# A change to a kernel

A Trainium2 kernel in raw Bass for eight cores. Each change is traced through the code before it is run; then its result is given, and at the end why.

## The inputs

From the reference program:

~~~python
kernel_name = 'mk_prb_d1_jaxref_1024_f0a4fb'
~~~

The reference program's inputs, by name, type and shape, before any split over the cores:

~~~text
L0_attn_x: float32 [2, 8192, 1024]
L0_attn_norm1_scale: float32 [1024]
L0_attn_norm2_scale: float32 [1024]
L0_attn_w_qkv: float32 [1024, 3072]
L0_attn_w_out: float32 [1024, 1024]
L0_attn_w_gate: float32 [1024, 1024]
L0_attn_b_gate: float32 [1024]
L0_attn_pos_bias: float32 [44, 16]
L0_attn_w_ffn_gate: float32 [1024, 2816]
L0_attn_w_ffn_up: float32 [1024, 2816]
L0_attn_w_ffn_down: float32 [2816, 1024]
L0_attn_offsets: int32 [44]
L0_ffn_w1_w: float32 [4096, 1024]
L0_ffn_w1_s: float32 [4096]
L0_ffn_w2_w: float32 [4096, 1024]
L0_ffn_w2_s: float32 [4096]
L0_ffn_h1_w: float32 [4096, 4096]
L0_ffn_h1_s: float32 [4096]
L0_ffn_h2_w: float32 [4096, 4096]
L0_ffn_h2_s: float32 [4096]
L0_ffn_w3_w: float32 [1024, 4096]
L0_ffn_w3_s: float32 [1024]
~~~

## The kernel

This version passes the check below. Parts that the changes do not touch are left out, as marked.

~~~python
from contextlib import ExitStack
import numpy as np
import ml_dtypes
import concourse.bass as bass
import concourse.mybir as mybir
from concourse.bass_utils import run_bass_kernel_spmd
F32 = mybir.dt.float32
BF16 = mybir.dt.bfloat16
AF = mybir.ActivationFunctionType
ALU = mybir.AluOpType
AX = mybir.AxisListType
BF = ml_dtypes.bfloat16
D = 1024
H = 16
NCORES = 8
OWN = 2048
FFA = 2816
FFH = 4096
QT_N = OWN // 128
NEG = -1.0e30
FORMS = ("B11", "B21", "B22", "T1", "T2", "T3", "T4")
ORDER = ("B11", "T1", "T2", "T3", "B21", "T4", "B22")
T_AT = {"T1": 1, "T3": 2, "T2": 3, "T4": 4}
QUARTER = {"A11": 0, "A12": 1, "A21": 2, "A22": 3}
DENSE = 128
GL = 384
C_G1, C_G2, C_S1, C_S2, C_H1, C_H2, C_S3, C_CV, C_TOK, C_TB, C_N = 0, 8, 16, 48, 80, 112, 144, 152, 156, 172, 173
def _runs(positions):
    runs = []
    i, n = 0, len(positions)
    while i < n:
        j = i + 1
        step = positions[j] - positions[i] if j < n else 1
        while j < n and positions[j] - positions[j - 1] == step:
            j += 1
        runs.append((i, step, j - i))
        i = j
    return runs
def _split(offsets):
    desc = sorted((int(o) for o in offsets), reverse=True)
    sparse = [o for o in desc if o > DENSE]
    return desc, sparse, [o for o in desc if o <= DENSE]
def build_nc(offsets):
    desc, sparse, dense = _split(offsets)
    NSP = len(sparse)
    assert NSP >= 1 and dense
    HALO = ((max(desc) + 511) // 512) * 512
    TOT = OWN + HALO
    NB = TOT // 512
    HB = HALO // 512
    nc = bass.Bass("TRN2", target_bir_lowering=False)
    def din(name, shape, dt=F32):
        return nc.dram_tensor(name, shape, dt, kind="ExternalInput")
    def dint(name, shape, dt):
        return nc.dram_tensor(name, shape, dt, kind="Internal")
# ... lines 56 to 69 left out
    out_t = nc.dram_tensor("out", [8, 128, OWN], F32, kind="ExternalOutput")
# ... lines 71 to 82 left out
    def sem(name):
        return ctx.enter_context(nc.semaphore(name))
    def sb(stack, name, shape, dt):
        return stack.enter_context(nc.sbuf_tensor(name, shape, dt))
    def ps(stack, name, shape, dt=F32):
        return stack.enter_context(nc.psum_tensor(name, shape, dt))
# ... lines 89 to 99 left out
    def cst(c, n=1):
        return s_cst[:, c:c + n]
# ... lines 102 to 201 left out
    R = [s_R0, s_R1]
# ... lines 203 to 217 left out
    p_S = ps(sp2, "p_S", [128, 1024])
    p_av = ps(sp2, "p_av", [128, 512])
    p_T = ps(sp2, "p_T", [128, 1024], BF16)
    sp2.close()
    p_o = [ps(sp1, f"p_o{i}", [128, 512]) for i in range(2)]
    p_sr = [ps(sp1, f"p_sr{i}", [128, 512]) for i in range(2)]
    sp1.close()
    pA, pB = p_f[0][:, 0:512], p_f[0][:, 512:1024]
    pXY = [p_f[1][:, 0:512], p_f[1][:, 512:1024]]
    q_cst, q_x, q_wm = sem("q_cst"), [sem(f"q_x{i}") for i in range(2)], [sem(f"q_wm{i}") for i in range(8)]
    q_bg, q_bsp = sem("q_bg"), sem("q_bsp")
    q_scat, q_gtab, q_grep = sem("q_scat"), sem("q_gtab"), sem("q_grep")
    q_xn = sem("q_xn")
    q_st = [sem(f"q_st{i}") for i in range(2)]
    q_b = [sem(f"q_b{i}") for i in range(9)]
    q_hs = [sem(f"q_hs{i}") for i in range(3)]
    q_xh = sem("q_xh")
    q_spA, q_spB = sem("q_spA"), sem("q_spB")
    q_F = {f: sem(f"q_F{f}") for f in FORMS}
    q_R0 = [sem(f"q_R0{i}") for i in range(4)]
    q_R1 = sem("q_R1")
    q_ksp = [sem(f"q_ksp{i}") for i in range(2)]
    q_qu = [sem(f"q_qu{i}") for i in range(2)]
    q_kv = [sem(f"q_kv{i}") for i in range(4)]
    q_gu = [sem(f"q_gu{i}") for i in range(2)]
    q_tab, q_gd, q_id = sem("q_tab"), sem("q_gd"), sem("q_id")
    q_xx = [sem(f"q_xx{i}") for i in range(2)]
    q_o1 = [sem(f"q_o1{i}") for i in range(2)]
    q_wo, q_gT, q_xnb, q_r1 = sem("q_wo"), [sem(f"q_gT{i}") for i in range(2)], sem("q_xnb"), sem("q_r1")
    q_fl = [sem(f"q_fl{i}") for i in range(2)]
    q_out = [sem(f"q_out{i}") for i in range(2)]
    t_stat, t_gm, t_f, t_h, t_p = sem("t_stat"), sem("t_gm"), sem("t_f"), sem("t_h"), sem("t_p")
    t_qk, t_av, t_o, t_sr = sem("t_qk"), sem("t_av"), sem("t_o"), sem("t_sr")
    t_tr, t_gt, t_pt = sem("t_tr"), sem("t_gt"), sem("t_pt")
    v_init, v_xb, v_var, v_apl, v_ga = sem("v_init"), sem("v_xb"), sem("v_var"), sem("v_apl"), sem("v_ga")
    v_f, v_e, v_s, v_t, v_p = sem("v_f"), sem("v_e"), sem("v_s"), sem("v_t"), sem("v_p")
    v_att, v_fix, v_fin = sem("v_att"), sem("v_fix"), sem("v_fin")
    v_r1, v_xn2, v_pre = sem("v_r1"), sem("v_xn2"), sem("v_pre")
    a_sq, a_m2, a_ln, a_ev, a_sig = sem("a_sq"), sem("a_m2"), sem("a_ln"), sem("a_ev"), sem("a_sig")
    a_f, a_h, a_p, a_psp, a_ex = sem("a_f"), sem("a_h"), sem("a_p"), sem("a_psp"), sem("a_ex")
    a_qk, a_gt, a_pt = sem("a_qk"), sem("a_gt"), sem("a_pt")
    a_rq, a_rr = sem("a_rq"), sem("a_rr")
    def own(b):
        return b >= HB
    apl_end = []
    n = 0
    for b in range(NB):
        n += 12 if own(b) else 10
        apl_end.append(n)
    gm_evac, gm_first = [], []
    na = nv = 0
    for b in range(NB):
        gm_first.append(len(gm_evac))
        for tt in range(4):
            for w in range(4 if own(b) else 2):
                for half in range(2):
                    if w < 3:
                        na += 1
                        gm_evac.append((a_ev, na))
                    else:
                        nv += 1
                        gm_evac.append((v_ga, nv))
    N_GM, N_EV, N_GA = len(gm_evac), na, nv
    def ev_before(b, tt):
        return 16 * min(b, HB) + 24 * max(0, b - HB) + (6 if own(b) else 4) * tt
    def ga_before(b, tt):
        return 8 * max(0, b - HB) + (2 * tt if own(b) else 0)
    NP = 64
    STEPS = []
    for r in range(2):
        STEPS += [("W", r, j) for j in range(16)] + [("H", r, i) for i in range(32)]
    first_point, n_points = [], 0
    for (kind, _, _) in STEPS:
        first_point.append(n_points)
        n_points += 4 if kind == "W" else 5
    NU = QT_N * 4
    base = [u * n_points // NU for u in range(NU)] + [n_points]
    att_v, att_t, att_a, att_s = {}, {}, {}, {}
    def put(table, point, what, u):
        table.setdefault(point, []).append((what, u))
    for u in range(NU):
        if u:
            put(att_v, base[u], "close", u - 1)
            put(att_t, base[u], "values", u - 1)
            put(att_t, base[u] + 3, "gT", u - 1)
            put(att_a, base[u] + 3, "gcopy", u - 1)
            put(att_s, base[u] + 4, "store", u - 1)
        put(att_v, base[u], "prod", u)
        put(att_t, base[u], "qkT", u)
        put(att_a, base[u], "qkcopy", u)
        put(att_t, base[u] + 1, "scores", u)
        put(att_v, base[u] + 1, "sums", u)
        if u + 1 < NU:
            put(att_s, base[u] + 2, "kvload", u + 1)
        put(att_v, base[u] + 2, "soft", u)
        put(att_a, base[u] + 2, "exps", u)
        put(att_v, base[u] + 4, "weigh", u)
        put(att_t, base[u] + 4, "PT", u)
        put(att_a, base[u] + 4, "ptcopy", u)
        put(att_v, base[u] + 5, "total", u)
        if u + 2 < NU:
            put(att_s, base[u] + 6, "load", u + 2)
        if u % 16 == 15 and u + 1 < NU:
            put(att_s, base[u] + 4, "table", u // 16 + 1)
    def n_qk(u):
        return 2 * u + (u + 15) // 16
    NV = 16
    sp_runs = _runs(sparse)
    def tg(r, oc, w):
        return 64 * r + 2 * oc + w + 1
    OFF = (0, 2)
    occ = [[] for _ in range(9)]
    landed = [0] * 9
    b_w12, free_w12, land_w12 = {}, {}, {}
    b_h, free_h, land_h = {}, {}, {}
    xh_blk, xh_free = [], []
    for r in range(2):
        x_blk = [(OFF[r] + 6 + n) % 9 for n in range(3)]
        xh_blk.append(x_blk)
        xh_free.append([occ[b] for b in x_blk])
        for b in x_blk:
            occ[b] = [(t_f, tg(r, 31, 1))]
        for oc in range(32):
            b = OFF[r] + oc % 6
            b_w12[r, oc], free_w12[r, oc] = b, occ[b]
            landed[b] += 16
            land_w12[r, oc] = (q_b[b], landed[b])
            occ[b] = [(t_f, tg(r, oc, 1))]
        for i in range(32):
            g = 32 * r + i
            gone = [("A11", [(t_h, 7 * g + 1), (v_s, 4 * g + 3)]), ("S1", [(t_h, 7 * g + 2), (v_s, 4 * g + 2)]),
                    ("S2", [(t_h, 7 * g + 3), (v_s, 4 * g + 4)]), ("A21", [(t_h, 7 * g + 4)]),
                    ("A22", [(t_h, 7 * g + 6)]), ("A12", [(t_h, 7 * g + 5), (v_s, 4 * g + 4)]),
                    ("S4", [(t_h, 7 * g + 7)])]
            for k, (what, free) in enumerate(gone):
                b = (OFF[r] + 7 * i + k) % 9
                b_h[g, what], free_h[g, what] = b, occ[b]
                if what[0] == "A":
                    landed[b] += 16
                    land_h[g, what] = (q_b[b], landed[b])
                occ[b] = free
    def a_out(g, what):
        last = g % 32 == 15
        return 5 * g + {"P1": 1, "C11": 2, "C22": 4 if last else 3, "C21": 3 if last else 4, "C12": 5}[what]
    def n_t(g):
        return 4 * (32 * (g // 32) + 16 + g % 32)
    spA, spB = {}, {}
    nA = nB = 0
    for g in range(NP):
        if g % 32 != 15:
            nA += 16
        spA[g] = nA
        if g % 32 < 15:
            nB += 16
        spB[g] = nB
    sched = []
    n_slab = 0
    for hf in range(2):
        for oc in range(8):
            sched.append(("w3", hf, oc, n_slab + oc))
        n_slab += 8
    for th in range(2):
        for oc in range(22):
            sched.append(("fg", th, oc, n_slab + oc // 2))
            sched.append(("fu", th, oc, n_slab + oc // 2))
        n_slab += 11
    for oc in range(8):
        for th in range(2):
            sched.append(("fd", th, oc, n_slab + oc))
    n_slab += 8
    evac = []
    na = nv = 0
    for (kind, _, _, _) in sched:
        if kind == "fg":
# ... lines 392 to 400 left out
    def done(kind, f, oc):
        return evac[G_of[(kind, f, oc)]][1]
    def tensor_prog(t):
# ... lines 404 to 451 left out
        def gT(u):
            t.wait_ge(v_fin, 2 * (u + 1))
            t.wait_ge(a_pt, u + 1)
            for c in range(2):
                mm = t.transpose(p_T[:, 768 + c * 128:768 + (c + 1) * 128], s_gd[:, c * 128:(c + 1) * 128], s_id[:, :])
            mm.then_inc(t_gt, 1)
        def scores(u):
            n = u + u // 16 + 1
            t.wait_ge(a_qk, n_qk(u + 1))
            if u:
                t.wait_ge(v_att, NV * (u - 1) + 5)
            for h in range(4):
                r0, ch = (h % 2) * 64, h // 2
                for j in range(2):
                    c0 = (h % 2) * 512 + ch * 256 + j * 128
                    mm = t.matmul(p_S[:, c0:c0 + 128], qT3[r0:r0 + 64, ch, :], kT3[(n - 1 + j) & 1][r0:r0 + 64, ch, :],
                                  start=True, stop=True, tile_position=(r0, 0))
            mm.then_inc(t_qk, 1)
        def PT(u):
            t.wait_ge(a_ex, 4 * (u + 1))
            t.wait_ge(a_qk, n_qk(u + 1))
            if u:
                t.wait_ge(a_gt, u)
            for c in range(8):
                mm = t.transpose(p_T[:, c * 128:(c + 1) * 128], s_P[:, c * 128:(c + 1) * 128], s_id[:, :])
            mm.then_inc(t_pt, 1)
        def values(u):
            n = u + u // 16 + 1
            t.wait_ge(a_pt, u + 1)
            if u:
                t.wait_ge(v_fin, 2 * (u - 1) + 1)
            for h in range(4):
                for j in range(2):
                    mm = t.matmul(p_av[:, h * 64:(h + 1) * 64], PT3[:, 2 * h + j, :],
                                  s_kvt[(n - 1 + j) & 3][:, 256 + h * 64:256 + (h + 1) * 64],
                                  start=(h == 0 and j == 0), stop=(h == 3 and j == 1))
            mm.then_inc(t_av, 1)
        def attend(point):
            for (what, u) in att_t.get(point, ()):
                if what == "qkT":
                    qkT(u)
                elif what == "scores":
                    scores(u)
                elif what == "PT":
                    PT(u)
                elif what == "values":
                    values(u)
                else:
                    gT(u)
        def up(r, oc, w):
            if w == 0:
                t.wait_ge(*land_w12[r, oc])
                if oc:
                    t.wait_ge(a_f, 32 * r + oc)
                elif r:
                    t.wait_ge(a_h, a_out(31, "C11"))
                    t.wait_ge(v_e, 5 * 31 + 4)
            elif oc:
                t.wait_ge(v_f, 2 * (32 * r + oc))
            elif r:
                t.wait_ge(v_e, 5 * 31 + 5)
            wt = blk[b_w12[r, oc]]
            for kc in range(8):
                xh = blk[xh_blk[r][kc // 2]] if kc < 6 else s_stB[:, :]
                for b in range(2):
                    c0 = (kc & 1) * 1024 + b * 512
                    mm = t.matmul(p_f[w][:, b * 512:(b + 1) * 512], wt[:, w * 1024 + kc * 128:w * 1024 + (kc + 1) * 128],
                                  xh[:, c0:c0 + 512], start=(kc == 0), stop=(kc == 7))
            mm.then_inc(t_f, 1)
# ... lines 521 to 535 left out
                        t.wait_ge(a_h, a_out(g - 1, "C" + form[1:]))
                    else:
                        t.wait_ge(v_t, n_t(g - 1) + T_AT[form])
                mm = t.matmul(bank, wt[:, j * 128:(j + 1) * 128], s_F[form][:, j * 512:(j + 1) * 512],
                              start=(start and j == 0), stop=(j == 15), skip_group_check=not start)
            mm.then_inc(t_h, 1)
        def pair(g, s):
            r, i = g // 32, g % 32
            X, Y = pXY[g & 1], pXY[1 - (g & 1)]
            p0 = first_point[s]
            attend(p0)
            t.wait_ge(*land_h[g, "A11"])
            if i:
                t.wait_ge(a_h, a_out(g - 1, "C11"))
            else:
                t.wait_ge(a_f, 32 * (r + 1))
            product(g, pA, "A11", "B11")
            attend(p0 + 1)
            t.wait_ge(v_s, 4 * g + 1)
            if i:
                t.wait_ge(v_e, 5 * (g - 1) + 2)
            else:
                t.wait_ge(v_f, 64 * (r + 1))
            product(g, X, "S1", "T1")
            t.wait_ge(v_s, 4 * g + 2)
            if i:
                t.wait_ge(v_e, 5 * (g - 1) + 4)
            product(g, pB, "S2", "T2")
            attend(p0 + 2)
            t.wait_ge(v_s, 4 * g + 3)
            if i:
                t.wait_ge(v_e, 5 * (g - 1) + 5)
            product(g, Y, "A21", "T3")
            attend(p0 + 3)
            t.wait_ge(*land_h[g, "A12"])
            t.wait_ge(a_h, a_out(g, "P1"))
            product(g, pA, "A12", "B21", start=False)
            t.wait_ge(*land_h[g, "A22"])
            t.wait_ge(v_e, 5 * g + 1)
            product(g, pB, "A22", "T4")
            attend(p0 + 4)
            t.wait_ge(v_s, 4 * g + 4)
            t.wait_ge(v_e, 5 * g + 3)
            product(g, X, "S4", "B22", start=False)
        def out_proj(b):
            t.wait_ge(q_gT[b & 1], 16 * (b // 2 + 1))
            if b == 0:
                t.wait_ge(q_wo, 16)
                t.wait_ge(v_fin, 2 * NU)
                t.wait_ge(a_gt, NU)
            for oc in range(8):
                oi = b * 8 + oc
                if oi >= 2:
                    t.wait_ge(v_r1, oi - 1)
                for kc in range(8):
                    mm = t.matmul(p_o[oi & 1][:, :], wo3[:, kc, oc * 128:(oc + 1) * 128], gT3[b & 1][:, kc, :],
                                  start=(kc == 0), stop=(kc == 7))
                mm.then_inc(t_o, 1)
        def norm2(b):
            t.wait_ge(a_rq, b + 1)
            if b >= 2:
                t.wait_ge(a_rr, 2 * (b - 2) + 1)
            for c in range(8):
                mm = t.matmul(p_sr[b & 1][:, :], s_ones[:, :], rq3[:, c, :], start=(c == 0), stop=(c == 7))
            mm.then_inc(t_sr, 1)
        t.wait_ge(*gm_evac[N_GM - 3])
        t.wait_ge(a_ev, N_EV)
        t.wait_ge(v_ga, N_GA)
        t.wait_ge(q_id, 16)
        for s, (kind, r, i) in enumerate(STEPS):
            if kind == "W":
                if i == 0:
                    t.wait_ge(q_xh, 64 * (r + 1))
                for n in range(4):
                    attend(first_point[s] + n)
                    up(r, 2 * i + n // 2, n & 1)
            else:
                pair(32 * r + i, s)
        values(NU - 1)
        gT(NU - 1)
        for G, (kind, f, oc, sl) in enumerate(sched):
            t.wait_ge(q_hs[(sl + 1) % 3], 16 * (sl // 3 + 1))
            if G == 0:
                t.wait_ge(a_h, a_out(NP - 1, "C11"))
                t.wait_ge(v_e, 5 * (NP - 1) + 4)
            elif G == 1:
                t.wait_ge(v_e, 5 * (NP - 1) + 5)
            else:
                t.wait_ge(*evac[G - 2])
            w = slab[(sl + 1) % 3]
            n_kc, w0 = {"w3": (32, 0), "fg": (8, (oc & 1) * 2048), "fu": (8, (oc & 1) * 2048 + 1024), "fd": (22, 0)}[kind]
            if kind == "fg" and oc == 0:
                t.wait_ge(v_xn2, 16 * (f + 1))
            if kind == "w3" and f == 1 and oc == 0:
                t.wait_ge(q_R1, 16)
            for kc in range(n_kc):
                if kind == "w3" and f == 0 and oc == 0 and kc % 8 == 0:
                    t.wait_ge(q_R0[kc // 8], 16)
                if oc == 0 and kind == "fd" and kc in (0, 21):
                    t.wait_ge(v_p, done("fu", f, 20 if kc == 0 else 21))
                for b in range(2):
                    if kind == "w3":
                        at = (kc // 2) * 2048 + ((1, 0), (2, 3))[kc & 1][b] * 512
                        src = R[f][:, at:at + 512]
                    elif kind == "fd":
                        src = hatt[:, kc, f * 1024 + b * 512:f * 1024 + (b + 1) * 512]
                    else:
                        src = xn23[:, kc, f * 1024 + b * 512:f * 1024 + (b + 1) * 512]
                    mm = t.matmul(p_f[G & 1][:, b * 512:(b + 1) * 512], w[:, w0 + kc * 128:w0 + (kc + 1) * 128], src,
                                  start=(kc == 0), stop=(kc == n_kc - 1))
            mm.then_inc(t_p, 1)
            if kind == "w3" and f == 1:
                (norm2 if oc & 1 else out_proj)(oc // 2)
    def vector_prog(v):
        v.memset(s_gpb[:, :], NEG).then_inc(v_init, 1)
        def cast(b):
            p = b & 1
            v.wait_ge(q_x[p], 16 * (b // 2 + 1))
            if b:
                v.wait_ge(t_stat, b)
            v.tensor_copy(s_xb[:, :], s_x32[p][:, :]).then_inc(v_xb, 1)
        def variance(b):
            v.wait_ge(t_stat, b + 1)
            v.wait_ge(a_m2, b + 1)
            if b:
                v.wait_ge(a_ln, 4 * b)
            v.tensor_sub(s_var[:, :], p_s2[b & 1][:, :], s_m2[:, :]).then_inc(v_var, 1)
            v.wait_ge(v_var, 2 * b + 1)
            v.tensor_scalar_max(s_var[:, :], s_var[:, :], 0.0).then_inc(v_var, 1)
        def center(b):
            p = b & 1
            for hh in range(2):
                cs = slice(4 * hh, 4 * hh + 4)
                v.tensor_sub(x323[p][:, cs, :], x323[p][:, cs, :],
                             p_s1[p][:, :].unsqueeze(1).broadcast_to((128, 4, 512))).then_inc(v_apl, 1)
        def scaled(b):
            p = b & 1
            n0 = apl_end[b - 1] if b else 0
            v.wait_ge(a_ln, 4 * (b + 1))
            if own(b):
                if b > HB:
                    v.wait_ge(q_xn, 16 * (b - HB))
                for hh in range(2):
                    cs = slice(4 * hh, 4 * hh + 4)
                    v.wait_ge(v_apl, n0 + hh + 1)
                    v.tensor_mul(xn3[:, cs, :], x323[p][:, cs, :],
                                 s_rstd[p][:, :].unsqueeze(1).broadcast_to((128, 4, 512))).then_inc(v_apl, 1)
            if b >= 2:
                v.wait_ge(t_gm, gm_first[b - 1])
# ... lines 685 to 690 left out
        def gates(b, tt):
            n0 = ga_before(b, tt)
            for half in range(2):
                v.wait_ge(t_gm, gm_first[b] + 8 * tt + 6 + half + 1)
                if n0 + half >= 2:
                    v.wait_ge(a_sig, n0 + half - 1)
                v.tensor_tensor(s_gt[half][:, :], p_gm[(gm_first[b] + 8 * tt + 6 + half) & 3][:, :],
                                s_bg[:, half * 512:(half + 1) * 512], ALU.add).then_inc(v_ga, 1)
# ... lines 699 to 718 left out
        def prod(u):
            i = u & 1
            if u == 0:
                v.wait_ge(q_bsp, 16)
                v.wait_ge(v_init, 3 + NSP)
            v.wait_ge(q_ksp[i], 16 * len(sp_runs) * (u // 2 + 1))
            v.wait_ge(q_qu[i], 16 * (u // 2 + 1))
            v.tensor_mul(prod3, ksp3[i][:, :, 0:256],
                         s_qu[i][:, :].unsqueeze(1).broadcast_to((128, NSP, 256))).then_inc(v_att, 1)
        def sums(u):
            qt, h4 = u % 16, u // 16
            n0 = NV * u
            v.wait_ge(v_att, n0 + 1)
            v.tensor_reduce(s_ssp[:, :], s_prod[:, :].rearrange("p (n d) -> p n d", d=64),
                            axis=AX.X, op=ALU.add).then_inc(v_att, 1)
            v.wait_ge(v_att, n0 + 2)
            v.tensor_add(ssp3, ssp3, bsp3[:, :, 4 * h4:4 * h4 + 4]).then_inc(v_att, 1)
            v.wait_ge(v_att, n0 + 3)
            v.tensor_add(ssp3, ssp3, mask3[:, qt, :].unsqueeze(2).broadcast_to((128, NSP, 4))).then_inc(v_att, 1)
# ... lines 738 to 759 left out
        def weigh(u):
            i = u & 1
            v.wait_ge(a_psp, u + 1)
            v.tensor_mul(prod4, ksp3[i][:, :, 256:512].rearrange("p o (h d) -> p o h d", h=4),
                         psp3.unsqueeze(3).broadcast_to((128, NSP, 4, 64))).then_inc(v_att, 1)
            v.tensor_reduce(s_ds[:, :], s_psp[:, :].rearrange("p (o h) -> p h o", o=NSP),
                            axis=AX.X, op=ALU.add).then_inc(v_att, 1)
        def total(u):
            n0 = NV * u
            v.wait_ge(v_att, n0 + 11)
# ... lines 770 to 781 left out
        def close(u):
            v.wait_ge(t_av, u + 1)
            v.wait_ge(v_att, NV * (u + 1))
            v.tensor_add(s_acc[:, :], p_av[:, 0:256], s_acc[:, :]).then_inc(v_fin, 1)
            if u:
                v.wait_ge(q_gd, 16 * u)
            v.wait_ge(v_fin, 2 * u + 1)
            v.tensor_mul(s_gd[:, :], s_acc[:, :], s_gr[:, :]).then_inc(v_fin, 1)
        def attend(point):
            for (what, u) in att_v.get(point, ()):
                if what == "prod":
                    prod(u)
                elif what == "sums":
                    sums(u)
                elif what == "soft":
                    soft(u)
                elif what == "weigh":
                    weigh(u)
                elif what == "total":
                    total(u)
                else:
                    close(u)
        def forms(n0, g11, g12, g21, g22, out):
            v.tensor_sub(out["T1"], g12, g11).then_inc(v_t, 1)
            v.tensor_sub(out["T3"], g22, g12).then_inc(v_t, 1)
            v.wait_ge(v_t, n0 + 1)
            v.tensor_sub(out["T2"], g22, out["T1"]).then_inc(v_t, 1)
            v.wait_ge(v_t, n0 + 3)
            v.tensor_sub(out["T4"], g21, out["T2"]).then_inc(v_t, 1)
        def in_place(i):
            return {f: s_F[f][:, i * 512:(i + 1) * 512] for f in FORMS}
        def gated(r, oc):
            v.wait_ge(t_f, tg(r, oc, 1))
            v.wait_ge(a_f, 32 * r + oc + 1)
            if r and oc == 0:
                v.wait_ge(q_spA, spA[31])
            F = in_place(oc // 2)
            for b in range(2):
                dst = F["B2" + "12"[b]] if oc & 1 else (tA["G12"] if b else F["B11"])
                v.scalar_tensor_tensor(dst, p_f[1][:, b * 512:(b + 1) * 512], cst(C_S2 + oc),
                                       si[oc & 1][:, b * 512:(b + 1) * 512], ALU.mult, ALU.mult).then_inc(v_f, 1)
        def forms_up(r, j):
            v.wait_ge(v_f, 2 * (32 * r + 2 * j + 1) + 2)
            F = in_place(j)
            forms(4 * (32 * r + j), F["B11"], tA["G12"], F["B21"], F["B22"], F)
        def forms_h(g):
            i = g % 32
            v.wait_ge(a_h, a_out(g, "C12"))
            if i < 15:
                if i:
                    v.wait_ge(q_spB, spB[g - 1])
                elif g:
                    v.wait_ge(q_spB, spB[g - 1])
                forms(n_t(g), tA["B11"], tA["G12"], tA["B21"], tA["B22"], tB)
            else:
                F = in_place(15)
                forms(n_t(g), F["B11"], tA["G12"], F["B21"], F["B22"], F)
        def release(waits):
            for (q, val) in waits:
                v.wait_ge(q, val)
        def sums_early(g):
            v.wait_ge(*land_h[g, "A21"])
            v.wait_ge(*land_h[g, "A22"])
            release(free_h[g, "S1"])
            v.tensor_add(blk[b_h[g, "S1"]], blk[b_h[g, "A21"]], blk[b_h[g, "A22"]]).then_inc(v_s, 1)
            v.wait_ge(*land_h[g, "A11"])
            release(free_h[g, "S2"])
            v.wait_ge(v_s, 4 * g + 1)
            v.tensor_sub(blk[b_h[g, "S2"]], blk[b_h[g, "S1"]], blk[b_h[g, "A11"]]).then_inc(v_s, 1)
            v.tensor_sub(blk[b_h[g, "A21"]], blk[b_h[g, "A11"]], blk[b_h[g, "A21"]]).then_inc(v_s, 1)
        def sum_late(g):
            v.wait_ge(*land_h[g, "A12"])
            release(free_h[g, "S4"])
            v.wait_ge(v_s, 4 * g + 2)
            v.tensor_sub(blk[b_h[g, "S4"]], blk[b_h[g, "A12"]], blk[b_h[g, "S2"]]).then_inc(v_s, 1)
        def last_out(g):
            v.wait_ge(t_h, 7 * g + 7)
            v.wait_ge(v_e, 5 * g + 3)
            v.tensor_add(t1, pXY[g & 1], t1).then_inc(v_e, 1)
        def pair(g, s):
            r, i = g // 32, g % 32
            X, Y = pXY[g & 1], pXY[1 - (g & 1)]
            p0 = first_point[s]
            if i:
                last_out(g - 1)
            attend(p0)
            if 0 < i <= 16:
                forms_h(g - 1)
            sum_late(g)
            attend(p0 + 1)
            v.wait_ge(t_h, 7 * g + 3)
            v.wait_ge(a_h, a_out(g, "P1"))
            v.tensor_add(t1, pB, t1).then_inc(v_e, 1)
            attend(p0 + 2)
            v.wait_ge(t_h, 7 * g + 4)
            v.wait_ge(v_e, 5 * g + 1)
            if i:
                v.wait_ge(a_h, a_out(g - 1, "C21"))
            v.tensor_add(t2, Y, t1).then_inc(v_e, 1)
            v.wait_ge(v_e, 5 * g + 2)
            if i:
                v.wait_ge(a_h, a_out(g - 1, "C22"))
            v.tensor_add(t3, X, t2).then_inc(v_e, 1)
            attend(p0 + 3)
            if i < 31:
                sums_early(g + 1)
            v.wait_ge(t_h, 7 * g + 6)
            v.tensor_add(t2, pB, t2).then_inc(v_e, 1)
            attend(p0 + 4)
            if i == 31:
                last_out(g)
        def residual(b):
            v.wait_ge(q_xnb, 16 * (b + 1))
            if b:
                v.wait_ge(q_r1, 16 * b)
                v.wait_ge(a_rq, b)
                v.wait_ge(v_xn2, 8 * b)
            for oc in range(8):
                oi = b * 8 + oc
                v.wait_ge(t_o, oi + 1)
                v.tensor_add(r13[:, oc, :], p_o[oi & 1][:, :], xnb3[:, oc, :]).then_inc(v_r1, 1)
        def norm2(b):
            v.wait_ge(a_rr, 2 * (b + 1))
            v.wait_ge(v_r1, 8 * (b + 1))
            for c in range(8):
                v.scalar_tensor_tensor(xn23[:, c, b * 512:(b + 1) * 512], r13[:, c, :], cst(C_G2 + c),
                                       s_rr[b & 1][:, :], ALU.mult, ALU.mult).then_inc(v_xn2, 1)
        def preadd(k):
            i = k & 1
            v.wait_ge(q_fl[i], 32 * (k // 2 + 1))
            v.tensor_add(s_rl[i][:, :], s_rl[i][:, :], s_ol[i][:, :]).then_inc(v_pre, 1)
        for s, (kind, r, i) in enumerate(STEPS):
            if kind == "W":
                for n in range(4):
                    attend(first_point[s] + n)
                    if n & 1:
                        gated(r, 2 * i + n // 2)
                forms_up(r, i)
                if i == 15:
                    sums_early(32 * r)
            else:
                pair(32 * r + i, s)
        close(NU - 1)
        n_w3 = n_fd = 0
        for G, (kind, f, oc, sl) in enumerate(sched):
            if kind == "w3":
                i = n_w3 & 1
                v.wait_ge(t_p, G + 1)
                v.wait_ge(q_xx[i], 16 * (n_w3 // 2 + 1))
                if n_w3 >= 2:
                    v.wait_ge(q_o1[i], 16 * (n_w3 // 2))
                v.scalar_tensor_tensor(s_oo[i][:, :], p_f[G & 1][:, :], cst(C_S3 + oc), s_xx[i][:, :],
                                       ALU.mult, ALU.add).then_inc(v_p, 1)
                n_w3 += 1
                if f == 1:
                    (norm2 if oc & 1 else residual)(oc // 2)
            elif kind == "fu":
                v.wait_ge(t_p, G + 1)
                v.wait_ge(a_p, done("fg", f, oc))
                hv = hatt[:, oc, f * 1024:(f + 1) * 1024]
                v.tensor_mul(hv, hv, p_f[G & 1][:, :]).then_inc(v_p, 1)
            elif kind == "fd":
                i = n_fd & 1
                preadd(n_fd)
                v.wait_ge(t_p, G + 1)
                if n_fd >= 2:
                    v.wait_ge(q_out[i], 16 * (n_fd // 2))
                v.wait_ge(v_pre, n_fd + 1)
                v.tensor_add(s_os[i][:, :], p_f[G & 1][:, :], s_rl[i][:, :]).then_inc(v_p, 1)
                n_fd += 1
    def scalar_prog(a):
        def square(b, q0, q1):
            p = b & 1
            if q0 == 0:
                a.wait_ge(q_x[p], 16 * (b // 2 + 1))
                if b:
                    a.wait_ge(t_stat, b)
            for q in range(q0, q1):
                a.activation(s_sq[:, q * 1024:(q + 1) * 1024], s_x32[p][:, q * 1024:(q + 1) * 1024],
                             AF.Square).then_inc(a_sq, 1)
        def rsqrts(b):
            p = b & 1
            a.wait_ge(t_stat, b + 1)
            if b:
                a.wait_ge(v_var, 2 * b)
            a.activation(s_m2[:, :], p_s1[p][:, :], AF.Square).then_inc(a_m2, 1)
            a.wait_ge(v_var, 2 * b + 2)
            if b >= 2:
                a.wait_ge(v_apl, apl_end[b - 2])
            a.activation(s_rstd[p][:, :], s_var[:, :], AF.Ln, bias=cst(C_CV)).then_inc(a_ln, 1)
            a.activation(s_ra[p][:, :], s_var[:, :], AF.Ln, bias=cst(C_CV + 1), scale=1.0 + 1.0e-6).then_inc(a_ln, 1)
            a.wait_ge(a_ln, 4 * b + 1)
            a.activation(s_rstd[p][:, :], s_rstd[p][:, :], AF.Exp, scale=-0.5).then_inc(a_ln, 1)
            a.wait_ge(a_ln, 4 * b + 2)
            a.activation(s_ra[p][:, :], s_ra[p][:, :], AF.Exp, scale=-0.5).then_inc(a_ln, 1)
        n_tile = [0]
        def evacuate(b, tt):
            k = n_tile[0]
            i = k & 1
            n_tile[0] += 1
            if k >= 2:
                a.wait_ge(q_st[i], store_count(k - 2))
            gi = gm_first[b] + (8 if own(b) else 4) * tt
            for w in range(3 if own(b) else 2):
                for half in range(2):
                    a.wait_ge(t_gm, gi + 1)
                    if w < 2:
                        a.activation(kv4[i][:, 2 * half:2 * half + 2, w, :],
                                     p_gm[gi & 3][:, :].rearrange("p (g e) -> p g e", g=2),
                                     AF.Copy).then_inc(a_ev, 1)
                    else:
# ... lines 993 to 1018 left out
        def exps(u):
            a.wait_ge(v_att, NV * u + 10)
            a.activation(s_psp[:, :], s_ss2[:, :], AF.Exp).then_inc(a_psp, 1)
            if u:
                a.wait_ge(t_pt, u)
            for h in range(4):
                hs = slice(h * 256, (h + 1) * 256)
                a.activation(s_P[:, hs], s_scr[:, hs], AF.Exp, bias=s_nm[:, h:h + 1],
                             accum_out=s_db[:, h:h + 1]).then_inc(a_ex, 1)
        def qkcopy(u):
            n = u + u // 16 + 1
            a.wait_ge(t_tr, u + 1)
            if u:
                a.wait_ge(t_qk, u)
            a.activation(s_qT[:, :], p_T[:, 0:256], AF.Copy).then_inc(a_qk, 1)
            a.activation(s_kT[n & 1][:, :], p_T[:, 256:512], AF.Copy).then_inc(a_qk, 1)
            if u % 16 == 0:
                a.activation(s_kT[(n - 1) & 1][:, :], p_T[:, 512:768], AF.Copy).then_inc(a_qk, 1)
        def gcopy(u):
            a.wait_ge(t_gt, u + 1)
            a.activation(s_gd[:, :], p_T[:, 768:1024], AF.Copy).then_inc(a_gt, 1)
        def ptcopy(u):
            a.wait_ge(t_pt, u + 1)
            if u:
                a.wait_ge(t_av, u)
            a.activation(s_PT[:, :], p_T[:, :], AF.Copy).then_inc(a_pt, 1)
        def attend(point):
            for (what, u) in att_a.get(point, ()):
                if what == "qkcopy":
                    qkcopy(u)
                elif what == "exps":
                    exps(u)
                elif what == "ptcopy":
                    ptcopy(u)
                else:
                    gcopy(u)
        def silu(r, oc):
            a.wait_ge(t_f, tg(r, oc, 0))
            n = 32 * r + oc
            if r and oc == 0:
                a.wait_ge(a_h, 5 * 32)
            if oc >= 2:
                a.wait_ge(v_f, 2 * (n - 1))
            a.activation(si[oc & 1], p_f[0][:, :], AF.Silu, scale=cst(C_S1 + oc)).then_inc(a_f, 1)
        def hidden(g, what, src):
            r, i = g // 32, g % 32
            col = (C_H1 if i < 16 else C_H2) + 2 * (i % 16) + (what[1] == "2")
            if what == "C12":
                dst = tA["G12"]
            elif i == 15:
                dst = s_F["B" + what[1:]][:, 15 * 512:16 * 512]
            else:
                dst = tA["B" + what[1:]]
            a.activation(dst, src, AF.Gelu, scale=cst(col)).then_inc(a_h, 1)
        def late(g):
            a.wait_ge(v_e, 5 * g + 5)
            hidden(g, "C12", t1)
        def pair(g, s):
            r, i = g // 32, g % 32
            p0 = first_point[s]
            if i:
                late(g - 1)
            attend(p0)
            a.wait_ge(t_h, 7 * g + 1)
            if i == 0:
                a.wait_ge(v_f, 64 * (r + 1))
            else:
                a.wait_ge(a_h, a_out(g - 1, "C12"))
            a.activation(t1, pA, AF.Copy).then_inc(a_h, 1)
            attend(p0 + 1)
            attend(p0 + 2)
            a.wait_ge(t_h, 7 * g + 5)
            if i:
                a.wait_ge(q_spA, spA[g - 1])
                if i <= 16:
                    a.wait_ge(v_t, n_t(g - 1) + 4)
            elif g:
                a.wait_ge(q_spA, spA[g - 1])
            hidden(g, "C11", pA)
            attend(p0 + 3)
            if i == 15:
                a.wait_ge(v_e, 5 * g + 4)
                hidden(g, "C21", t2)
                a.wait_ge(t_h, 7 * g + 7)
                hidden(g, "C22", t3)
            else:
                a.wait_ge(v_e, 5 * g + 3)
                hidden(g, "C22", t3)
                a.wait_ge(v_e, 5 * g + 4)
                hidden(g, "C21", t2)
            attend(p0 + 4)
            if i == 31:
                late(g)
        for s, (kind, r, i) in enumerate(STEPS):
            if kind == "W":
                for n in range(4):
                    attend(first_point[s] + n)
                    if n % 2 == 0:
                        silu(r, 2 * i + n // 2)
            else:
                pair(32 * r + i, s)
        gcopy(NU - 1)
        for G, (kind, f, oc, sl) in enumerate(sched):
            if kind == "w3" and f == 1 and oc % 2 == 0:
                b = oc // 2
                a.wait_ge(v_r1, 8 * (b + 1))
                if b:
                    a.wait_ge(t_sr, b)
                a.activation(s_rq[:, :], s_r1[:, :], AF.Square).then_inc(a_rq, 1)
            elif kind == "w3" and f == 1:
                b = oc // 2
                a.wait_ge(t_sr, b + 1)
                if b >= 2:
                    a.wait_ge(v_xn2, 8 * (b - 1))
                a.activation(s_rr[b & 1][:, :], p_sr[b & 1][:, :], AF.Ln, bias=cst(C_CV + 2)).then_inc(a_rr, 1)
                a.wait_ge(a_rr, 2 * b + 1)
                a.activation(s_rr[b & 1][:, :], s_rr[b & 1][:, :], AF.Exp, scale=-0.5).then_inc(a_rr, 1)
            elif kind == "fg":
                if f == 0 and oc == 0:
                    a.wait_ge(q_o1[0], 16 * 8)
                    a.wait_ge(q_o1[1], 16 * 8)
                a.wait_ge(t_p, G + 1)
                a.activation(hatt[:, oc, f * 1024:(f + 1) * 1024], p_f[G & 1][:, :], AF.Silu).then_inc(a_p, 1)
    tiles = [(b, tt) for b in range(NB) for tt in range(4)]
    def store_count(k):
        return 16 * sum(3 if own(tiles[j][0]) else 1 for j in range(k & 1, k + 1, 2))
    def gpsimd_prog(g):
        for i in range(8):
            g.dma_start(s_wm[i][:, :], wm_in.ap()[i]).then_inc(q_wm[i], 16)
        def up(r, oc):
            for (q, val) in free_w12[r, oc]:
                g.wait_ge(q, val)
            b = b_w12[r, oc]
            g.dma_start(blk[b], w12_in.ap()[oc]).then_inc(q_b[b], 16)
        def quarter(n, what):
            for (q, val) in free_h[n, what]:
                g.wait_ge(q, val)
            b = b_h[n, what]
            m = n % 32
            g.dma_start(blk[b], hq_in[m // 16].ap()[m % 16][QUARTER[what]]).then_inc(q_b[b], 16)
        for r in range(2):
            for oc in range(32):
                up(r, oc)
            for n in range(32 * r, 32 * r + 32):
                for what in ("A11", "A21", "A22", "A12") if n % 32 else ("A21", "A22", "A12", "A11"):
                    quarter(n, what)
        srcs = [(w3_in, i) for i in range(8)] * 2 + [(wf_in, i) for i in range(11)] * 2 + [(wd_in, i) for i in range(8)]
        for sl, (src, i) in enumerate(srcs):
            k = (sl + 1) % 3
            if sl >= 3:
                g.wait_ge(t_p, slab_last[sl - 3] + 1)
            else:
                for (q, val) in occ[2 * k] + occ[2 * k + 1]:
                    g.wait_ge(q, val)
            n = 22 * 128 if src is wd_in else 4096
            g.dma_start(slab[k][:, 0:n], src.ap()[i]).then_inc(q_hs[k], 16)
            if sl == 4:
                g.wait_ge(v_fin, 2 * NU)
                g.wait_ge(q_gd, 16 * NU)
                g.dma_start(s_wo[:, :], wout_in.ap()).then_inc(q_wo, 16)
    def sync_prog(s):
        def load_x(b):
            p = b & 1
            if b >= 2:
                s.wait_ge(v_apl, apl_end[b - 2])
                s.wait_ge(a_sq, 4 * (b - 1))
            s.dma_start(x323[p], x_in.ap()[b]).then_inc(q_x[p], 16)
        load_x(0)
        s.dma_start(s_cst[:, 0:C_N], cst_in.ap()).then_inc(q_cst, 16)
        s.dma_start(s_ones[:, :], ones_in.ap()).then_inc(q_cst, 16)
        load_x(1)
        s.wait_ge(v_init, 1)
        i0 = len(desc) - len(dense)
# ... lines 1192 to 1199 left out
        def store_tile(k):
            b, tt = tiles[k]
            i = k & 1
            r = (b * 4 + tt) * 128
            s.wait_ge(a_ev, ev_before(b, tt) + (6 if own(b) else 4))
            s.dma_start(d_kv.ap()[r:r + 128, :], s_kv[i][:, :]).then_inc(q_st[i], 16)
            if own(b):
                s.dma_start(d_q.ap()[r - HALO:r - HALO + 128, :], s_qs[i][:, :]).then_inc(q_st[i], 16)
                s.wait_ge(a_sig, ga_before(b, tt) + 2)
                s.dma_start(d_g.ap()[r - HALO:r - HALO + 128, :], s_gs[i][:, :]).then_inc(q_st[i], 16)
        def load_half(r):
            n = 0
            for b in xh_blk[r]:
                for (q, val) in xh_free[r][n // 2]:
                    s.wait_ge(q, val)
                s.dma_start(blk[b].rearrange("p (c t) -> p c t", c=2),
                            d_xn.ap().rearrange("c p t -> p c t")[:, n:n + 2, r * 1024:(r + 1) * 1024]).then_inc(q_xh, 16)
                n += 2
            s.dma_start(s_stB[:, :].rearrange("p (c t) -> p c t", c=2),
                        d_xn.ap().rearrange("c p t -> p c t")[:, n:n + 2, r * 1024:(r + 1) * 1024]).then_inc(q_xh, 16)
# ... lines 1220 to 1239 left out
        def tile_row(n):
            return HALO + (n % 17 - 1) * 128, n // 17
        def load(u):
            h4, qt = u // 16, u % 16
            i = u & 1
            r = HALO + qt * 128
            if u >= 2:
                s.wait_ge(v_att, NV * (u - 2) + 16)
                s.wait_ge(t_tr, u - 1)
            for (k, step, cnt) in sp_runs:
                src = bass.AP(d_kv, (r - sparse[k]) * 2048 + h4 * 512, [[2048, 128], [-step * 2048, cnt], [1, 512]])
                s.dma_start(ksp3[i][:, k:k + cnt, :], src).then_inc(q_ksp[i], 16)
            s.dma_start(s_qu[i][:, :], d_q.ap()[qt * 128:(qt + 1) * 128, h4 * 256:(h4 + 1) * 256]).then_inc(q_qu[i], 16)
            s.dma_start(s_gu[i][:, :], d_g.ap()[qt * 128:(qt + 1) * 128, h4 * 256:(h4 + 1) * 256]).then_inc(q_gu[i], 16)
        def kvload(u):
            if u >= 2:
                s.wait_ge(t_av, u - 1)
            n = u + u // 16 + 1
            for k in ((n - 1, n) if u % 16 == 0 else (n,)):
                r, h4 = tile_row(k)
                s.dma_start(s_kvt[k & 3][:, :], d_kv.ap()[r:r + 128, h4 * 512:(h4 + 1) * 512]).then_inc(q_kv[k & 3], 16)
        def table(h4):
            if h4:
                s.wait_ge(v_att, NV * (16 * h4 - 1) + 5)
            s.dma_start(tab3, bass.AP(d_grep, 4 * h4 * 128 * GL + 127,
                                      [[GL - 1, 128], [128 * GL, 4], [1, 256]])).then_inc(q_tab, 16)
        def store(u):
            qt, h4 = u % 16, u // 16
            s.wait_ge(a_gt, u + 1)
            s.dma_start(d_gT.ap().rearrange("c p t -> p c t")[:, 2 * h4:2 * h4 + 2, qt * 128:(qt + 1) * 128],
                        s_gd[:, :].rearrange("p (c t) -> p c t", c=2)).then_inc(q_gd, 16)
        def attend(point):
            for (what, u) in att_s.get(point, ()):
                if what == "load":
                    load(u)
                elif what == "kvload":
                    kvload(u)
                elif what == "table":
                    table(u)
                else:
                    store(u)
        def spill(g):
            r, i = g // 32, g % 32
            if i < 15:
                s.wait_ge(a_h, a_out(g, "C21"))
                dst = d_frm[r].ap().rearrange("f p (j t) -> p f j t", j=16)
                s.dma_start(dst[:, 0:3, i, :], s_stA[:, 512:2048].rearrange("p (f t) -> p f t", f=3)).then_inc(q_spA, 16)
                s.wait_ge(v_t, n_t(g) + 4)
                s.dma_start(dst[:, 3:7, i, :], s_stB[:, :].rearrange("p (f t) -> p f t", f=4)).then_inc(q_spB, 16)
            elif i > 15:
                s.wait_ge(a_h, a_out(g, "C12"))
                s.dma_start(d_hid[r].ap()[:, (i - 16) * 2048:(i - 15) * 2048], s_stA[:, :]).then_inc(q_spA, 16)
        def reload(r, k):
            g = 32 * r + 15
            f = ORDER[k]
            s.wait_ge(t_h, 7 * g + k + 1)
            if f[0] == "B":
                s.wait_ge(q_spA, spA[g])
            else:
                s.wait_ge(q_spB, spB[g])
            s.dma_start(s_F[f][:, 0:15 * 512], d_frm[r].ap()[FORMS.index(f)][:, 0:15 * 512]).then_inc(q_F[f], 16)
        def reload_h0(k):
            s.wait_ge(t_h, 7 * (NP - 1) + k + 1)
            s.dma_start(s_R0[:, k * 8192:(k + 1) * 8192], d_hid[0].ap()[:, k * 8192:(k + 1) * 8192]).then_inc(q_R0[k], 16)
        s.wait_ge(q_st[0], store_count(len(tiles) - 2))
        s.wait_ge(q_st[1], store_count(len(tiles) - 1))
        s.wait_ge(q_grep, 16 * H)
        s.wait_ge(v_ga, N_GA)
        s.dma_start(s_id[:, :], ident_in.ap()).then_inc(q_id, 16)
        table(0)
        load(0)
        kvload(0)
        load(1)
        for st, (kind, r, i) in enumerate(STEPS):
            p0 = first_point[st]
            n = 32 * r + i
            if kind == "W":
                attend(p0)
                if i == 0 and r:
                    spill(31)
                attend(p0 + 1)
                attend(p0 + 2)
                attend(p0 + 3)
            else:
                attend(p0)
                if i:
                    spill(n - 1)
                if i == 16:
                    reload(r, 5)
                    reload(r, 6)
                attend(p0 + 1)
                if i == 15:
                    reload(r, 0)
                elif n == NP - 1:
                    reload_h0(0)
                elif i == 31:
                    load_half(1)
                attend(p0 + 2)
                if i == 15:
                    reload(r, 1)
                    reload(r, 2)
                elif n == NP - 1:
                    reload_h0(1)
                    reload_h0(2)
                attend(p0 + 3)
                if i == 15:
                    reload(r, 3)
                elif n == NP - 1:
                    reload_h0(3)
                attend(p0 + 4)
                if i == 15:
                    reload(r, 4)
        spill(NP - 1)
        store(NU - 1)
        def last_matrix(hf):
            for oc in range(8):
                k = hf * 8 + oc
                i = k & 1
                if k >= 2:
                    s.wait_ge(v_p, done("w3", (k - 2) // 8, (k - 2) % 8))
                src = x_in.ap().rearrange("b p c t -> p c b t")[:, oc, HB + 2 * hf:HB + 2 * hf + 2, :]
                s.dma_start(s_xx[i][:, :].rearrange("p (b t) -> p b t", b=2), src).then_inc(q_xx[i], 16)
                if k == 0:
                    s.wait_ge(q_spA, spA[NP - 1])
                    s.dma_start(s_R1[:, :], d_hid[1].ap()).then_inc(q_R1, 16)
                    s.wait_ge(q_gd, 16 * NU)
                    load_gT(0)
                    load_gT(1)
                if k == 8:
                    s.wait_ge(t_p, 8)
                    load_xnb(0)
                if oc >= 1:
                    store_o1(k - 1)
                if hf == 1 and oc & 1:
                    b = oc // 2
                    s.wait_ge(v_r1, 8 * (b + 1))
                    s.dma_start(d_r1.ap().rearrange("c p t -> p c t")[:, :, b * 512:(b + 1) * 512], r13).then_inc(q_r1, 16)
                    if b < 3:
                        load_xnb(b + 1)
                        if b + 2 < 4:
                            load_gT(b + 2)
            store_o1(hf * 8 + 7)
        def store_o1(k):
            hf, oc = k // 8, k % 8
            s.wait_ge(v_p, done("w3", hf, oc))
            s.dma_start(d_o1.ap()[oc][:, hf * 1024:(hf + 1) * 1024], s_oo[k & 1][:, :]).then_inc(q_o1[k & 1], 16)
        def load_xnb(b):
            if b:
                s.wait_ge(v_r1, 8 * b)
            s.dma_start(xnb3, d_xn.ap().rearrange("c p t -> p c t")[:, :, b * 512:(b + 1) * 512]).then_inc(q_xnb, 16)
        def load_gT(b):
            if b >= 2:
                s.wait_ge(t_o, 8 * (b - 1))
            s.dma_start(gT3[b & 1], d_gT.ap().rearrange("c p t -> p c t")[:, :, b * 512:(b + 1) * 512]).then_inc(q_gT[b & 1], 16)
        s.wait_ge(t_h, 7 * NP)
        s.wait_ge(a_h, 5 * NP)
        s.wait_ge(v_att, NV * NU)
# ... lines 1397 to 1428 left out
_NC_CACHE = {}
def kernel(**inputs):
# ... lines 1431 to 1434 left out
    HALO = ((max(desc) + 511) // 512) * 512
    TOT = OWN + HALO
# ... lines 1437 to 1443 left out
    def f32(name):
        return np.asarray(inputs[name], dtype=np.float32)
    def con(a):
        return np.ascontiguousarray(a, dtype=np.float32)
    def cols(name):
        return f32(name).reshape(-1, 128).T
    def moving(w):
        return w.reshape(8, 128, -1, 512).transpose(2, 1, 0, 3).reshape(-1, 128, 8 * 512)
    def station(w_oi):
        o, i = w_oi.shape
        return w_oi.reshape(o // 128, 128, i // 128, 128).transpose(0, 3, 2, 1)
    def quarters(w_oi):
        w = station(w_oi).reshape(16, 2, 128, 16, 2, 128).transpose(0, 1, 4, 2, 3, 5)
        return w.reshape(16, 4, 128, 2048)
# ... lines 1458 to 1480 left out
    fixed = [cols("L0_attn_norm1_scale"), cols("L0_attn_norm2_scale"), cols("L0_ffn_w1_s"), cols("L0_ffn_w2_s"),
             cols("L0_ffn_h1_s"), cols("L0_ffn_h2_s"), cols("L0_ffn_w3_s"),
             np.tile(np.array([[1.0e-5, 1.0e-11, 1.0e-6, 0.0]], dtype=np.float32), (128, 1)),
# ... lines 1484 to 1505 left out
~~~

## The check

Each version is built for the chip and then run in the instruction-level simulator with its race detector on. The run must end, and the outputs must be finite and agree with the reference within bounds. A version can fail by a data race, a semaphore race, a deadlock, NaN or inf, wrong values, a read of memory that it has not written, or a refusal by the build. The simulator fills memory that was never written with NaN and refuses most reads of bytes that still belong to an earlier tile. The race detector takes semaphore waits and drains, with what follows from them, as order. Queue order serves between TensorE's matmuls and transposes, except in the row-tile case below; on another engine it does not order a compute instruction's write after an earlier compute instruction's read, whatever the distance. It also counts as data races, when nothing orders them, two engines on one PSUM bank and 32-partition quadrant, reads included; two matmuls from different row tiles of one tiling mode into one bank and quadrant; and two Pool instructions in which different Q7 cores both read or both write the same 16 partitions, the cores being counted from each operand's start partition. A wait on an engine's compute instruction covers its earlier compute instructions. Most reads of SBUF or PSUM bytes last written under another tensor's name are refused, padding included.

## Change 1, to the kernel above

~~~diff
--- before.py
+++ after.py
@@ -289,7 +289,7 @@
     first_point, n_points = [], 0
     for (kind, _, _) in STEPS:
         first_point.append(n_points)
-        n_points += 4 if kind == "W" else 5
+        n_points += 0 if kind == "W" else 5
     NU = QT_N * 4
     base = [u * n_points // NU for u in range(NU)] + [n_points]
     att_v, att_t, att_a, att_s = {}, {}, {}, {}
@@ -607,7 +607,6 @@
                 if i == 0:
                     t.wait_ge(q_xh, 64 * (r + 1))
                 for n in range(4):
-                    attend(first_point[s] + n)
                     up(r, 2 * i + n // 2, n & 1)
             else:
                 pair(32 * r + i, s)
@@ -912,10 +911,8 @@
             v.tensor_add(s_rl[i][:, :], s_rl[i][:, :], s_ol[i][:, :]).then_inc(v_pre, 1)
         for s, (kind, r, i) in enumerate(STEPS):
             if kind == "W":
-                for n in range(4):
-                    attend(first_point[s] + n)
-                    if n & 1:
-                        gated(r, 2 * i + n // 2)
+                gated(r, 2 * i)
+                gated(r, 2 * i + 1)
                 forms_up(r, i)
                 if i == 15:
                     sums_early(32 * r)
@@ -1111,10 +1108,8 @@
                 late(g)
         for s, (kind, r, i) in enumerate(STEPS):
             if kind == "W":
-                for n in range(4):
-                    attend(first_point[s] + n)
-                    if n % 2 == 0:
-                        silu(r, 2 * i + n // 2)
+                silu(r, 2 * i)
+                silu(r, 2 * i + 1)
             else:
                 pair(32 * r + i, s)
         gcopy(NU - 1)
@@ -1314,12 +1309,8 @@
             p0 = first_point[st]
             n = 32 * r + i
             if kind == "W":
-                attend(p0)
                 if i == 0 and r:
                     spill(31)
-                attend(p0 + 1)
-                attend(p0 + 2)
-                attend(p0 + 3)
             else:
                 attend(p0)
                 if i:
~~~

### Trace

1. The hunks in order.
 - `n_points += 0 if kind == "W" else 5`: changes `first_point`, `n_points`, `base`, and so every key of `att_v`, `att_t`, `att_a`, `att_s`.
 - `tensor_prog`: drops `attend` from the W steps; `up` keeps its order.
 - `vector_prog`: drops `attend` from the W steps; `gated(r, 2 * i)`, `gated(r, 2 * i + 1)`, then `forms_up`.
 - `scalar_prog`: drops `attend` from the W steps; `silu` twice.
 - `sync_prog`: drops four `attend` calls from the W steps; `spill(31)` stays.
 - No buffer, bank, shape or semaphore is new.

2. The numbers. Before, `n_points` was 2·(16·4 + 32·5) = 448, so `base[u]` = 7u. After, it is 2·32·5 = 320, so `base[u] = u * 320 // 64` = 5u. Points run 0 to 319. Pair g has `first_point` 5g, since the 32 H steps of each half supply 5 each, so unit u begins exactly at pair u.

3. Are all 320 points still visited? `pair` calls `attend(p0)` to `attend(p0 + 4)` on the tensor, vector and scalar engines, and the sync loop does the same in its else branch. Pairs 0 to 63 give 0 to 319 once each. A W step has a `first_point` equal to that of the next H step, but it no longer attends, so nothing is issued twice. This closes.

4. Does the order inside one point survive spacing 5? `put(att_v, base[u] + 5, "total", u)` now lands on `base[u+1]`. It is appended in trip u, before trip u+1 appends `close` u and `prod` u+1. At point 5 the vector list is total 0, close 0, prod 1. `close` waits `v.wait_ge(v_att, NV * (u + 1))`, so total ahead of it is the needed order. On sync, `load` u+2 falls on 5u + 6, that is `base[u+1] + 1`, ahead of `kvload` u+2 at `base[u+1] + 2`. Order among the units is kept.

5. First trip. Vector pair 0: prod 0 at point 0, sums 0 at 1, soft 0 at 2, weigh 0 at 4. Tensor: qkT 0 at 0, scores 0 at 1, PT 0 at 4. Scalar: qkcopy 0, exps 0 at 2, ptcopy 0 at 4. `exps` needs v_att 10 and soft stands at the same point on vector; `weigh` needs `a_psp` 1 from exps. No engine is asked to wait for something behind its own position in these lines.

6. A middle trip, u = 31, at pair 31 (p0 = 155). Sync runs `load(32)` at 156 (needs v_att 16·31 from total 30 at vector point 155, and `t_tr` 31), then `load_half(1)`, whose waits include `t_h` and `v_s` values of late pairs. Could this hold back something pair 31 itself needs? `kvload(32)` at 157 and `store(30)` at 159 stand behind it. Unit 32 is used only at pair 32, and `q_gd` 16·31 is asked by `close(31)`, also at pair 32. Pair 31 can therefore finish first, and no cycle appears.

7. The W phase. `silu` for n ≥ 2 waits `v_f` 2(n − 1), given by `gated` n − 2; `gated` waits `a_f` n + 1 and `t_f`. With silu 2i and 2i+1 back to back this still advances: silu 3 needs `v_f` 4, which gated 0 and 1 deliver. At r = 1, `gated` waits `q_spA, spA[31]`, and `spill(31)` is issued in sync at W i == 0, behind pair 31's attends. Those attends are satisfied as in step 6. Closed by those lines.

8. Now the end of the schedule. u = 63: `base[63]` = 315. prod at 315, sums at 316, soft at 317, weigh at 319 on vector; qkT 315, scores 316, PT 319 on tensor; qkcopy, exps and ptcopy likewise on scalar. Is the total of unit 63 in range? Its key is 315 + 5 = 320. Step 3 gives 319 as the last visited point: the last pair runs `p0 = 315` to `attend(p0 + 4)`. Before the change the key was 441 + 5 = 446, below 448. So `total(63)` sits in `att_v[320]` and no `attend` reads that entry.

9. Is it issued elsewhere? After the STEPS loop the vector engine runs only `close(NU - 1)`; tensor runs `values(NU - 1)` and `gT(NU - 1)`; scalar runs `gcopy(NU - 1)`; sync runs `store(NU - 1)`. None of them calls total. The other late keys are safe: store, gT, gcopy and values for u = 63 are explicit, and the last `load` is put in trip 61, at 311.

10. What depends on it? `close(63)` has `v.wait_ge(v_att, NV * (u + 1))`, that is 16·64 = 1024. Units 0 to 62 bring at most 1008. In unit 63, `exps` waits for count 10, then `weigh` adds two, the 11th and 12th; `total` opens with `v.wait_ge(v_att, n0 + 11)` and follows weigh. The body of `total` is partly left out, but 16 per unit is the constant in `load` and `close`, and after weigh only `total` remains to raise 12 to 16. Hence `v_att` stops near 1020.

11. Who else stalls? Vector never leaves `close(63)`, so `v_fin` does not reach 128. `gT(63)` on tensor waits `v_fin` 128 and blocks; `gcopy(63)` waits `t_gt` 64; sync `store(63)` waits `a_gt` 64. Pool stops once its slab waits on `t_p` cannot be met. No engine has an independent increment of `v_att` in the printed lines, so no schedule escapes.

12. Could another fault come earlier? Removing the attends moves attention work into the H steps only. Cross-engine hand-offs keep their semaphore waits, and the relative unit order is the same (steps 4 to 7). The gated and silu order is unchanged. The hidden bodies of `total`, `soft` and `qkT` cannot be checked for a tighter reuse, but nothing printed suggests a race there.

13. Weighing. The one finding is certain on every schedule: the last unit's total falls on point 320, one past the final visited point, and `close(63)` waits for a count that never arrives. The forecast is a run that does not end, with vector stuck after pair 63 and the other engines waiting behind it.

Verdict before the run: it deadlocks (chance of passing: 2 in 100).

### Result

The version deadlocked.

~~~text
DeadlockException: Deadlock detected!
simulate(): machine quiescent with 5 timeline(s) still parked — deadlock:
  Core 0: DVE is stuck at I-24095 (EventSemaphore, just before kernel.py:784): v_att (Sem194) is 1020 and must be >= 1024. Everything found on this core that adds to it has run; DVE I-24090 (TensorReduce, kernel.py:764) is the last in program order.
  Core 0: PE is stuck at I-14893 (EventSemaphore, just before kernel.py:456): v_fin (Sem196) is 126 and must be >= 128. DVE I-24096 (TensorTensor, kernel.py:784) would add 1, but comes 1 instruction after I-24095, where DVE is stuck; 1 more instruction would add to it.
  Core 0: PL is stuck at I-27977 (EventSemaphore, just before kernel.py:1169): t_p (Sem176) is 0 and must be >= 1. PE I-14967 (Matmult, kernel.py:643) would add 1, but comes 74 instructions after I-14893, where PE is stuck; 119 more instructions would add to it.
  Core 0: ACT is stuck at I-27012 (EventSemaphore, just before kernel.py:1036): t_gt (Sem182) is 63 and must be >= 64. PE I-14896 (Matmult, kernel.py:456) would add 1, but comes 3 instructions after I-14893, where PE is stuck.
  Core 0: SP is stuck at I-29252 (EventSemaphore, just before kernel.py:1264): a_gt (Sem211) is 63 and must be >= 64. ACT I-27013 (Activation, kernel.py:1036) would add 1, but comes 1 instruction after I-27012, where ACT is stuck.
~~~

## Trying a fix

Steps 8 to 10 found it: `v_att` holds 1020, DVE's last counted increment is the reduction in `weigh`, and `close` wants 1024. A repair must issue `total(63)` once; the vector tail suits, since moving `base` would shorten a gap to 4 and put `close` before `total`.

~~~diff
--- before.py
+++ after.py
@@ -919,4 +919,5 @@
             else:
                 pair(32 * r + i, s)
+        total(NU - 1)
         close(NU - 1)
         n_w3 = n_fd = 0
~~~

`total(63)` now follows `weigh(63)` and supplies the last four increments, so `close(63)` passes and `gT`, `gcopy` and `store` follow, which also frees Pool. Entry 320 is never attended, so no count doubles. The left-out body of `total` and the tail after the attention, which this version never reached, could still hide a race, but their waits are those of the passing version. Chance of passing: 92 in 100.

The patched version passed the check.

The run confirms that the missing `total(63)` was the fault and that the left-out tail held no second one for the check; the patched version was not run on a chip. It cures the fault by supplying the missing work and increments, keeps attention out of the W steps and adds no wait beyond those that `total` itself contains, such as `v.wait_ge(v_att, n0 + 11)`. It gives up only a place for that total inside the last pair. No other printed place needs mending.

## Why change 1 failed

The rule comes from the code: work keyed at a point that no `attend` visits is not emitted, and a count that `close` awaits needs each of its increments emitted. Before the change the largest vector key, 446, lay below 448 points, so the table alone emitted the last total. A chip would hang too, as the Trainium skill's page on debugging hangs lists unsatisfiable semaphore waits as a cause.

The trace in hindsight. Steps 8 to 11 decided it and hold. Step 7 has one false phrase, without effect: "`silu` for n ≥ 2 waits `v_f`"; the code tests `if oc >= 2`, so n = 32 and 33 take no such wait. Step 1's "every key" is also a little too wide, without effect: `base[0]` stays 0, so the keys put in trip 0 do not change. Step 10 leaned on the left-out body of `total` for its four increments; the passing run bears this out, since adding that one call lets `close(63)` through. Step 12's doubt about tighter reuse in left-out bodies is settled as far as the simulator goes, since the patched version keeps the spacing of 5 and passes.

To carry over. When a change shrinks a point counter that keys deferred work, compute the last unit's largest key (base plus its biggest offset) and check it against the last point visited, or for an explicit call after the loop.
